# A change to a kernel

A Trainium2 kernel in raw Bass. Each change is traced through the code before it is run; then its result is given, and at the end why.

## The inputs

From the reference program:

~~~python
kernel_name = 'mk_cond_resid_d1_seqx_r4_12d635'
_drawn_inputs = setup_inputs
def setup_inputs(seed: int=0):
    np.random.seed(seed)
    _w = jnp.asarray
    def _rec_inputs():
        import jax
        import jax.numpy as jnp
        _rk = jax.random.key(seed)
        x = -7.109e-05 + 0.9999 * jax.random.normal(jax.random.fold_in(_rk, 1), (32, 64, 1024), jnp.float32)
        _lenS = 64 - jax.random.randint(jax.random.fold_in(_rk, 7), (32,), 0, max(1, 64 // 4) + 1, jnp.int32)
        _lenS2 = 64 - jax.random.randint(jax.random.fold_in(_rk, 8), (32,), 0, max(1, 64 // 4) + 1, jnp.int32)
        condB_scale = 0.000342416 + 0.0128191 * jax.random.normal(jax.random.fold_in(_rk, 11), (32,), jnp.float32)
        itok_Bx4096x4096_0_255 = jax.random.randint(jax.random.fold_in(_rk, 12), (32, 1024, 1024), 0, 64, jnp.int32)
        condB_wscale = jax.random.uniform(jax.random.fold_in(_rk, 13), (32,), jnp.float32, 0.0, 0.00091742)
        itok_Bx4096_0_255 = jax.random.randint(jax.random.fold_in(_rk, 15), (32, 1024), 0, 64, jnp.int32)
        condB_bscale = jax.random.uniform(jax.random.fold_in(_rk, 16), (32,), jnp.float32, 0.0, 0.000800939)
        return (x, condB_scale, itok_Bx4096x4096_0_255, condB_wscale, itok_Bx4096_0_255, condB_bscale, _lenS)
    x, condB_scale, itok_Bx4096x4096_0_255, condB_wscale, itok_Bx4096_0_255, condB_bscale, _lenS = _rec_inputs()
    def _L0_cond_setup():
        import jax, jax.numpy as jnp
        import numpy as np
        key = jax.random.key(seed)
        ks = jax.random.split(key, 10)
        N, OUT, IN = (8, 1024, 1024)
        B, S = (8, 512)
        return {'x': jax.random.normal(ks[0], (B, S, IN), dtype=jnp.float32), 'weight': jax.random.normal(ks[1], (OUT, IN), dtype=jnp.float32) * 0.02, 'bias': jax.random.normal(ks[2], (OUT,), dtype=jnp.float32) * 0.02, 'scale': jax.random.normal(ks[3], (N,), dtype=jnp.float32) * 0.01, 'wq': jax.random.randint(ks[4], (N, OUT, IN), 0, 64, dtype=jnp.int32), 'wscale': jax.random.uniform(ks[5], (N,), dtype=jnp.float32) * 0.001, 'wzp': jax.random.randint(ks[6], (N,), 0, 64, dtype=jnp.int32), 'bq': jax.random.randint(ks[7], (N, OUT), 0, 64, dtype=jnp.int32), 'bscale': jax.random.uniform(ks[8], (N,), dtype=jnp.float32) * 0.001, 'bzp': jax.random.randint(ks[9], (N,), 0, 64, dtype=jnp.int32)}
    _L0_cond_all = _L0_cond_setup()
    _L0_cond_in = {k: v for k, v in _L0_cond_all.items() if k in ('weight', 'bias')}
    del _L0_cond_all
    return {'x': x, 'condB_scale': condB_scale, 'itok_Bx4096x4096_0_255': itok_Bx4096x4096_0_255, 'condB_wscale': condB_wscale, 'itok_Bx4096_0_255': itok_Bx4096_0_255, 'condB_bscale': condB_bscale, '_lenS': _lenS, 'L0_cond_weight': _L0_cond_in['weight'], 'L0_cond_bias': _L0_cond_in['bias']}
def setup_inputs(seed=0):
    import zlib
    import numpy as np
    out = dict(_drawn_inputs(seed))
    spreads = {}
    factors = {'condB_scale': 38.424,
     'condB_wscale': 200.0,
     'condB_bscale': 200.0,
     'L0_cond_weight': 200.0,
     'L0_cond_bias': 200.0}
    for name, (base, spread) in spreads.items():
        noise = np.random.default_rng([zlib.crc32(name.encode()), seed]).standard_normal(out[name].shape)
        drawn = base * np.exp(spread * noise) if base else spread * noise
        out[name] = jnp.asarray(drawn.astype(out[name].dtype))
    for name, factor in factors.items():
        out[name] = (out[name] * factor).astype(out[name].dtype)
    return out
~~~

## The kernel

This version passes the check below.

~~~python
from contextlib import ExitStack
import concourse.bass as bass
from concourse import mybir
ALU = mybir.AluOpType
ACT = mybir.ActivationFunctionType
AX = mybir.AxisListType
F32 = mybir.dt.float32
I32 = mybir.dt.int32
P = 128
F = 4
G = P // F
R = 4
H = P // 2
V = 6
LATE = 4
BANK = 512
BIG = 4
RING = 5
X_TILE = 4
def cond_linear_residual(nc: bass.Bass, x, scale, wq, wscale, bq, bscale, zp, weight, bias, out):
    N, OUT, IN = wq.shape
    TOK = x.shape[0] * x.shape[1]
    KT = IN // P
    TT = TOK // P
    QT = BANK // P
    Q = TT // QT
    NB = OUT // P
    SLOT = 2 * IN
    NF = N // F
    BLOCKS = OUT // P - V // 2
    TILES = BLOCKS * NF
    COLS = BLOCKS * P
    PAIRS = Q // 2
    assert Q == 4 and N % F == 0 and TT % X_TILE == 0 and NF > RING + 1 and P == R * G and H == 2 * G and V > 3
    x_rows = x.rearrange("b s k -> (b s) k").rearrange("(p t) k -> p t k", t=TT)
    out_rows = out.rearrange("b s o -> (b s) o").rearrange("(p t) o -> p t o", t=TT)
    ctx = ExitStack()
    with ctx:
        def sb(name, shape, dt=F32):
            return ctx.enter_context(nc.sbuf_tensor(name, shape, dt))
        def sem(name):
            return ctx.enter_context(nc.semaphore(name))
        ring = sb("ring", [P, BIG, 2, SLOT], I32)
        xT = sb("xT", [P, KT, TOK])
        wgt = sb("wgt", [P, IN])
        folded = sb("folded", [P, 2, BANK])
        WT = sb("WT", [P, KT * P])
        yT = sb("yT", [P, BANK])
        y = sb("y", [P, TT, OUT])
        ident = sb("ident", [P, P])
        fold = sb("fold", [P, G])
        group = sb("group", [P, F])
        coef_f = sb("coef_f", [P, NF])
        zp_sum = sb("zp_sum", [P, 1])
        b_cols = sb("b_cols", [P, 3])
        b_coef = sb("b_coef", [P, F])
        b_col = sb("b_col", [P, BLOCKS + V])
        acc = ctx.enter_context(nc.psum_tensor("acc", [P, Q, BANK], F32))
        turn = ctx.enter_context(nc.psum_tensor("turn", [P, 4, BANK], F32))
        tile_loaded = [sem(f"tile_loaded{s}") for s in range(BIG)]
        small_loaded = [sem(f"small_loaded{s}") for s in range(RING)]
        x_loaded = [sem(f"x_loaded{i}") for i in range(TT // X_TILE)]
        wgt_loaded = sem("wgt_loaded")
        stage_loaded = sem("stage_loaded")
        coefs_loaded = sem("coefs_loaded")
        bias_loaded = sem("bias_loaded")
        bscale_loaded = sem("bscale_loaded")
        zeroed = sem("zeroed")
        picked = sem("picked")
        ident_ready = sem("ident_ready")
        resid_in_wgt = sem("resid_in_wgt")
        stage_zeroed = sem("stage_zeroed")
        resid_added = sem("resid_added")
        setup = sem("setup")
        row_ready = sem("row_ready")
        coef_spread = sem("coef_spread")
        coef_ready = sem("coef_ready")
        b_rows_ready = sem("b_rows_ready")
        b_done = sem("b_done")
        b_taken = sem("b_taken")
        x_turned = sem("x_turned")
        xT_ready = sem("xT_ready")
        summed = sem("summed")
        wgt_read = sem("wgt_read")
        w_added = sem("w_added")
        w_folded = sem("w_folded")
        w_turned = sem("w_turned")
        last_multiplied = sem("last_multiplied")
        half_folded = sem("half_folded")
        half_ready = sem("half_ready")
        WT_ready = sem("WT_ready")
        bank_done = sem("bank_done")
        yT_ready = sem("yT_ready")
        y_turned = sem("y_turned")
        banks_free = sem("banks_free")
        stored = sem("stored")
        block = ctx.enter_context(nc.Block())
        BC = OUT // F
        b_rows = folded[:, 0, 0:BC]
        bq_rows = folded[:, 0, BC:2 * BC].bitcast(I32)
        bias_row = WT[0:1, 0:OUT]
        pick = yT[:, 0:P].rearrange("p (a c) -> p a c", a=F)
        def in_row(at, width):
            return yT[0:1, P + at * N:P + at * N + width]
        scale_row, wscale_row, bscale_row = in_row(0, N), in_row(1, N), in_row(2, N)
        zp_row = in_row(3, N).bitcast(I32)
        zp_terms = in_row(4, N)
        coef_row = in_row(5, N + 1)
        b_spread = folded[0:1, 1, 0:3 * N * F].rearrange("p (i n f) -> p i n f", i=3, n=N)
        ones_row = folded[0:1, 1, 3 * N * F:3 * N * F + P]
        coef = acc[:, Q - 1, 0:N + 1]
        b_spread_to = acc[:, Q - 1, 2 * N:2 * N + 3]
        def x_turn(t):
            return turn[:, t % 2 * 2:t % 2 * 2 + 2, :].rearrange("p s f -> p (s f)")
        PART = R * IN // TT
        def big_tile(t):
            return ring[:, t % BIG, :, :].rearrange("p h f -> p (h f)")
        def parted(tile):
            return tile.rearrange("p (t f) -> p t f", f=PART)
        block_W = y[:, :, OUT - PART:OUT]
        def block_W_half(j, h):
            at = (j * IN + h * BANK) // PART
            return y[:, at:at + BANK // PART, OUT - PART:OUT]
        def block_WT():
            return WT[:, :].rearrange("k (j o) -> k j o", o=P)
        def banks_of(n):
            return n * Q
        def halves_of(n):
            return n * 2
        BANKS = banks_of(BLOCKS)
        HALVES = halves_of(BLOCKS)
        first_free = TILES % BIG
        small_places = [(first_free, 0), ((first_free + 1) % BIG, 0), ((first_free + 1) % BIG, 1),
                        ((first_free + 2) % BIG, 0), ((first_free + 2) % BIG, 1)]
        stage = ring[:, first_free, 1, :].bitcast(F32)
        def W(v):
            return ring[:, (first_free + 3) % BIG, v % 2, :].bitcast(F32)
        last_product = W(V)
        def half_of(pairs, s):
            return pairs.rearrange("p (r k) -> p r k", r=2)[:, :, s * (IN // 2):(s + 1) * (IN // 2)]
        def small_tile(s):
            place, half = small_places[s % RING]
            return ring[:, place, half, :]
        def unit_WT(v):
            return (WT if v % 2 else wgt)[:, 0:KT * H].rearrange("k (j o) -> k j o", o=H)
        def unit_yT(b):
            return wgt[:, KT * H:KT * H + BANK] if b else yT[:, :]
        def y_bank(v, b):
            at = COLS + v * H
            return y[:, 2 * b * QT:2 * (b + 1) * QT, at:at + H].rearrange("p (h t) o -> p t h o", h=2)
        def bank(v, b):
            return v % 2 * PAIRS + b
        def as_bank(v, b):
            return acc[:, bank(v, b), :].rearrange("p (t h o) -> p t h o", h=2, o=H)
        def last_bank(q):
            return (bank(V - 1, 0) + q) % Q
        def last_yT(q):
            return unit_yT(q % 2)[:, 0:BANK // 2]
        def last_turned(q):
            return acc[:, last_bank(q), 0:BANK // 2].rearrange("p (t h o) -> p t h o", h=2, o=H)
        def last_y(q):
            return y[:, q * QT:(q + 1) * QT, OUT - H:OUT].rearrange("p (h t) o -> p t h o", h=2)
        def last_added(s):
            return turn[:, (V - 1 + s) % 2, 0:BANK // 2]
        def last_folded(s):
            return folded[:, 0, s * BANK // 2:(s + 1) * BANK // 2]
        def last_w_turned(s):
            return turn[:, 2 + (V - 1 + s) % 2, 0:BANK // 2].rearrange("k (j r c) -> k j r c", r=2, c=G)
        def last_WT(s):
            return unit_WT(V - 1)[:, s * KT // 2:(s + 1) * KT // 2, :].rearrange("k j (c r) -> k j r c", r=2)
        def unit_rows(v):
            return slice(COLS + v * H, COLS + (v + 1) * H)
        @block.sync
        def _(sp):
            for i in range(TT // X_TILE):
                sp.dma_start(y[:, i * X_TILE:(i + 1) * X_TILE, :], x_rows[:, i * X_TILE:(i + 1) * X_TILE, :]
                             ).then_inc(x_loaded[i], 16)
            for t in range(TILES):
                n, i = t // NF, t % NF
                if t >= BIG:
                    sp.wait_ge(summed, t - BIG + 1)
                sp.dma_start(big_tile(t),
                             wq[i:N:NF, n * P:(n + 1) * P, :].rearrange("a (c r) k -> c a (r k)", r=R)
                             ).then_inc(tile_loaded[t % BIG], 16)
                if n and i == BIG - 1:
                    sp.wait_ge(wgt_read, n)
                    sp.dma_start(wgt[:, :], weight[n * P:(n + 1) * P, :]).then_inc(wgt_loaded, 16)
            def load_stage(v):
                sp.dma_start(stage[0:P:F, :], weight[unit_rows(v), :].rearrange("(c r) k -> c (r k)", r=2)
                             ).then_inc(stage_loaded, 16)
            for s in range(V * NF):
                v, i = s // NF, s % NF
                sp.wait_ge(summed, TILES + s - RING + 1 if s >= RING else TILES - BIG + 1 + (s + 1) // 2)
                sp.dma_start(small_tile(s), wq[i:N:NF, unit_rows(v), :].rearrange("a (c r) k -> c a (r k)", r=2)
                             ).then_inc(small_loaded[s % RING], 16)
                if s == 0:
                    sp.wait_ge(stage_zeroed, 1)
                    load_stage(0)
                if i == RING and v + 1 < V:
                    sp.wait_ge(summed, TILES + v * NF + 1)
                    load_stage(v + 1)
            sp.wait_ge(banks_free, BANKS + (V - 2) * PAIRS)
            sp.dma_start(out_rows[:, :, 0:OUT - P], y[:, :, 0:OUT - P]).then_inc(stored, 16)
            for q in range(Q):
                sp.wait_ge(banks_free, BANKS + (V - 1) * PAIRS + q + 1)
                sp.dma_start(out_rows[:, q * QT:(q + 1) * QT, OUT - P:],
                             y[:, q * QT:(q + 1) * QT, OUT - P:]).then_inc(stored, 16)
            sp.wait_ge(stored, 16 * (1 + Q))
        @block.gpsimd
        def _(pool):
            nc.gpsimd.memset(ident[:, :], 0.0).then_inc(zeroed, 1)
            nc.gpsimd.memset(pick, 0.0).then_inc(zeroed, 1)
            nc.gpsimd.memset(ones_row[:, :], 1.0).then_inc(row_ready, 1)
            pool.wait_ge(zeroed, 2)
            nc.gpsimd.affine_select(out=ident[:, :], in_=ident[:, :], compare_op=ALU.not_equal, fill=1.0,
                                    base=0, pattern=[[-1, P]], channel_multiplier=1).then_inc(ident_ready, 1)
            for a in range(F):
                nc.gpsimd.affine_select(out=pick[:, a, :], in_=pick[:, a, :], compare_op=ALU.not_equal, fill=1.0,
                                        base=-a, pattern=[[-F, G]], channel_multiplier=1).then_inc(picked, 1)
            pool.wait_ge(ident_ready, 1)
            for n in range(BLOCKS):
                pool.wait_ge(wgt_loaded, 16 * (n + 1))
                diag = wgt[:, n * P:(n + 1) * P]
                nc.gpsimd.tensor_tensor(diag, diag, ident[:, :], ALU.add).then_inc(resid_in_wgt, 1)
            pool.wait_ge(summed, TILES - BIG + 1)
            nc.gpsimd.memset(stage[:, :], 0.0).then_inc(stage_zeroed, 1)
            for v in range(V):
                pool.wait_ge(stage_loaded, 16 * (v + 1))
                for r in range(2):
                    at = r * IN + COLS + v * H + r
                    diag = stage[:, at:at + H - 1:2]
                    nc.gpsimd.tensor_tensor(diag, diag, ident[:, 0:P:F], ALU.add).then_inc(resid_added, 1)
        @block.vector
        def _(dve):
            dve.wait_ge(picked, F)
            nc.vector.reduce_sum(fold[:, :], pick.rearrange("p a c -> p c a"), axis=AX.X).then_inc(setup, 1)
            nc.vector.reduce_sum(group[:, :], pick, axis=AX.X).then_inc(setup, 1)
            dve.wait_ge(coefs_loaded, 3 * 16)
            nc.vector.tensor_tensor(coef_row[:, 0:N], scale_row[:, :], wscale_row[:, :], ALU.mult).then_inc(row_ready, 1)
            nc.vector.tensor_tensor(zp_terms[:, :], scale_row[:, :], zp_row[:, :], ALU.mult).then_inc(setup, 1)
            dve.wait_ge(setup, 3)
            nc.vector.reduce_sum(coef_row[:, N:N + 1], zp_terms[:, :], axis=AX.X).then_inc(row_ready, 1)
            dve.wait_ge(bscale_loaded, 16)
            for i, row in enumerate((scale_row, bscale_row, zp_row)):
                nc.vector.tensor_copy(b_spread[:, i, :, :],
                                      row[:, :].rearrange("p (n f) -> p n f", f=1).to_broadcast([1, N, F])
                                      ).then_inc(row_ready, 1)
            dve.wait_ge(coef_spread, 1)
            nc.vector.tensor_scalar(coef_f[:, :], coef[:, 0:NF], group[:, 0:1], None, ALU.mult).then_inc(coef_ready, 1)
            nc.vector.tensor_copy(zp_sum[:, :], coef[:, N:N + 1]).then_inc(setup, 1)
            for a in range(1, F):
                dve.wait_ge(coef_ready, a)
                nc.vector.scalar_tensor_tensor(
                    out=coef_f[:, :], in0=coef[:, a * NF:(a + 1) * NF], scalar=group[:, a:a + 1], in1=coef_f[:, :],
                    op0=ALU.mult, op1=ALU.add).then_inc(coef_ready, 1)
            dve.wait_ge(coef_ready, F)
            dve.wait_ge(setup, 4)
            def bias_rows():
                nc.vector.tensor_copy(b_cols[:, :], b_spread_to).then_inc(setup, 1)
                dve.wait_ge(setup, 5)
                nc.vector.tensor_scalar(b_coef[:, :], group[:, :], b_cols[:, 0:1], None, ALU.mult).then_inc(b_rows_ready, 1)
                dve.wait_ge(bias_loaded, 2 * 16)
                nc.vector.tensor_scalar(b_rows, bq_rows, b_cols[:, 1:2], b_cols[:, 2:3],
                                        ALU.mult, ALU.add).then_inc(b_rows_ready, 1)
            for t in range(TILES):
                n, i = t // NF, t % NF
                if t == BIG - 1:
                    bias_rows()
                if i == 0:
                    if n:
                        dve.wait_ge(w_added, halves_of(n))
                    else:
                        dve.wait_ge(x_turned, TT)
                    dve.wait_ge(tile_loaded[t % BIG], 16 * (t // BIG + 1))
                    nc.vector.tensor_scalar(block_W, parted(big_tile(t)), coef_f[:, 0:1], None,
                                            ALU.mult).then_inc(summed, 1)
                else:
                    dve.wait_ge(tile_loaded[t % BIG], 16 * (t // BIG + 1))
                    dve.wait_ge(summed, t)
                    nc.vector.scalar_tensor_tensor(out=block_W, in0=parted(big_tile(t)), scalar=coef_f[:, i:i + 1],
                                                   in1=block_W, op0=ALU.mult, op1=ALU.add).then_inc(summed, 1)
            for s in range(V * NF - 1):
                v, i = s // NF, s % NF
                part = W(v)
                if i == 0:
                    dve.wait_ge(resid_added, 2 * (v + 1))
                    if v >= 2:
                        dve.wait_ge(w_added, HALVES + v - 1)
                    else:
                        dve.wait_ge(summed, TILES)
                dve.wait_ge(small_loaded[s % RING], 16 * (s // RING + 1))
                if i:
                    dve.wait_ge(summed, TILES + s)
                nc.vector.scalar_tensor_tensor(
                    out=part, in0=small_tile(s), scalar=coef_f[:, i:i + 1],
                    in1=part if i else stage[:, :], op0=ALU.mult, op1=ALU.add).then_inc(summed, 1)
            s = V * NF - 1
            dve.wait_ge(w_added, HALVES + V - 1)
            dve.wait_ge(small_loaded[s % RING], 16 * (s // RING + 1))
            for h in range(2):
                nc.vector.tensor_scalar(half_of(last_product, h), half_of(small_tile(s), h),
                                        coef_f[:, NF - 1:NF], None, ALU.mult).then_inc(last_multiplied, 1)
            dve.wait_ge(w_added, HALVES + V + 1)
            nc.vector.tensor_scalar(last_folded(1), last_added(1), zp_sum[:, 0:1], None, ALU.add).then_inc(half_folded, 1)
            dve.wait_ge(w_turned, HALVES + V + 1)
            nc.vector.tensor_copy(last_WT(1), last_w_turned(1)).then_inc(half_ready, 1)
            for q in range(Q):
                dve.wait_ge(y_turned, BANKS + (V - 1) * PAIRS + q + 1)
                nc.vector.tensor_copy(last_y(q), last_turned(q)).then_inc(banks_free, 1)
        @block.tensor
        def _(pe):
            pe.wait_ge(ident_ready, 1)
            for t in range(TT):
                if t == X_TILE:
                    pe.wait_ge(row_ready, 6)
                    for i in range(3):
                        nc.tensor.matmul(b_spread_to[:, i:i + 1], b_spread[:, i, :, :].rearrange("p n f -> p (n f)"),
                                         ones_row[:, 0:1], start=True, stop=True)
                    nc.tensor.matmul(coef, ones_row[:, :], coef_row[:, :], start=True, stop=True).then_inc(coef_spread, 1)
                if t % X_TILE == 0:
                    pe.wait_ge(x_loaded[t // X_TILE], 16)
                if t >= 2:
                    pe.wait_ge(xT_ready, t - 1)
                for k in range(KT):
                    mm = nc.tensor.transpose(x_turn(t)[:, k * P:(k + 1) * P],
                                             y[:, t, k * P:(k + 1) * P], ident[:, :])
                mm.then_inc(x_turned, 1)
            pe.wait_ge(b_rows_ready, 2)
            def bias_of(to, first):
                rows = to.shape[0]
                f, at = first // BC, first % BC
                nc.tensor.matmul(to, b_rows[:, at:at + rows], b_coef[:, f:f + 1], start=True, stop=False)
                return nc.tensor.matmul(to, bias_row[:, first:first + rows], ones_row[:, 0:1], start=False, stop=True)
            for n in range(BLOCKS):
                bias_of(acc[:, 0, n:n + 1], n * P)
            for v in range(V):
                for p0 in range(0, P, H):
                    mm = bias_of(acc[p0:p0 + H, 0, BLOCKS + v:BLOCKS + v + 1], COLS + v * H)
            mm.then_inc(b_done, 1)
            pe.wait_ge(xT_ready, TT)
            pe.wait_ge(setup, 1)
            def add_wgt(n):
                pe.wait_ge(resid_in_wgt, n + 1)
                for h in range(2):
                    if n:
                        pe.wait_ge(w_folded, halves_of(n - 1) + h + 1)
                    for j in range(R):
                        mm = nc.tensor.matmul(turn[j * G:(j + 1) * G, h, :], ident[:, j:P:R],
                                              wgt[:, h * BANK:(h + 1) * BANK], start=True, stop=False)
                mm.then_inc(wgt_read, 1)
            def add_block(n):
                pe.wait_ge(summed, (n + 1) * NF)
                for h in range(2):
                    for j in range(R):
                        mm = nc.tensor.matmul(turn[j * G:(j + 1) * G, h, :], fold[:, :], block_W_half(j, h),
                                              start=False, stop=True)
                    mm.then_inc(w_added, 1)
            def turn_block(n):
                for h in range(2):
                    pe.wait_ge(w_folded, halves_of(n) + h + 1)
                    if n:
                        pe.wait_ge(WT_ready, halves_of(n - 1) + h + 1)
                    for m in range(KT // 2):
                        mm = nc.tensor.transpose(turn[:, 2 + h, m * P:(m + 1) * P], folded[:, h, m * P:(m + 1) * P],
                                                 ident[:, :])
                    mm.then_inc(w_turned, 1)
            def block_back(n, q):
                pe.wait_ge(yT_ready, banks_of(n) + q + 1)
                for t in range(QT):
                    mm = nc.tensor.transpose(acc[:, q, t * P:(t + 1) * P], yT[:, t * P:(t + 1) * P], ident[:, :])
                mm.then_inc(y_turned, 1)
            def keep_warm(n):
                pe.wait_ge(summed, (n + 2) * NF - 1)
                pe.wait_ge(banks_free, banks_of(n) + 1)
                for k in range(4):
                    nc.tensor.matmul(acc[:, 0, :], xT[:, k, 0:P], xT[:, k, 0:BANK], start=True, stop=True)
            def add_w(v):
                pe.wait_ge(summed, TILES + (v + 1) * NF)
                pe.wait_ge(w_folded, HALVES + v - 1)
                for j in range(4):
                    rows = W(v)[:, j % 2 * IN:(j % 2 + 1) * IN].rearrange("p (m h k) -> p h m k", h=2, k=P)
                    mm = nc.tensor.matmul(turn[j * G:(j + 1) * G, v % 2, :], fold[:, :], rows[:, j // 2, :, :],
                                          start=True, stop=True)
                mm.then_inc(w_added, 1)
            def turn_w(v):
                pe.wait_ge(w_folded, HALVES + v + 1)
                pe.wait_ge(WT_ready, HALVES + v - 1)
                for m in range(KT // 2):
                    mm = nc.tensor.transpose(turn[:, 2 + v % 2, m * P:(m + 1) * P], folded[:, 0, m * P:(m + 1) * P],
                                             ident[:, :])
                mm.then_inc(w_turned, 1)
            def turn_back(v, b):
                pe.wait_ge(yT_ready, BANKS + v * PAIRS + b + 1)
                for t in range(QT):
                    mm = nc.tensor.transpose(acc[:, bank(v, b), t * P:(t + 1) * P],
                                             unit_yT(b)[:, t * P:(t + 1) * P], ident[:, :])
                mm.then_inc(y_turned, 1)
            def add_last():
                v = V - 1
                pe.wait_ge(w_folded, HALVES + v)
                pe.wait_ge(summed, TILES + V * NF - 1)
                for s in range(2):
                    add_half(W(v), s, start=True, stop=False)
                for s in range(2):
                    pe.wait_ge(last_multiplied, s + 1)
                    add_half(last_product, s, start=False, stop=True).then_inc(w_added, 1)
            def add_half(of, s, start, stop):
                for j in range(4):
                    rows = of[:, j % 2 * IN:(j % 2 + 1) * IN].rearrange("p (m h k) -> p h m k", h=2, k=P)
                    mm = nc.tensor.matmul(last_added(s)[j * G:(j + 1) * G, :], fold[:, :],
                                          rows[:, j // 2, 2 * s:2 * s + 2, :], start=start, stop=stop)
                return mm
            def turn_last():
                for s in range(2):
                    if s == 0:
                        pe.wait_ge(w_folded, HALVES + V)
                    else:
                        pe.wait_ge(half_folded, 1)
                    for m in range(2):
                        mm = nc.tensor.transpose(turn[:, 2 + (V - 1 + s) % 2, m * P:(m + 1) * P],
                                                 last_folded(s)[:, m * P:(m + 1) * P], ident[:, :])
                    mm.then_inc(w_turned, 1)
            add_wgt(0)
            add_block(0)
            turn_block(0)
            pe.wait_ge(b_taken, 1)
            for n in range(BLOCKS):
                for q in range(Q):
                    if n + 1 == BLOCKS and q == Q - 1:
                        add_w(0)
                    if n:
                        pe.wait_ge(banks_free, banks_of(n - 1) + q + 1)
                    for k in range(KT):
                        if q == 0 and k % (KT // 2) == 0:
                            pe.wait_ge(WT_ready, halves_of(n) + k // (KT // 2) + 1)
                        mm = nc.tensor.matmul(acc[:, q, :], block_WT()[:, k, :], xT[:, k, q * BANK:(q + 1) * BANK],
                                              start=(k == 0), stop=(k == KT - 1))
                    mm.then_inc(bank_done, 1)
                    if q:
                        block_back(n, q - 1)
                if n + 1 < BLOCKS:
                    add_wgt(n + 1)
                    block_back(n, Q - 1)
                    if n + 2 == BLOCKS:
                        keep_warm(n)
                    add_block(n + 1)
                    turn_block(n + 1)
                else:
                    turn_w(0)
                    block_back(n, Q - 1)
            for v in range(V - 1):
                pe.wait_ge(WT_ready, HALVES + v + 1)
                for b in range(PAIRS):
                    pe.wait_ge(banks_free, BANKS + (v - 2) * PAIRS + b + 1)
                    for k in range(KT):
                        if v + 1 < LATE and b and k == KT // 2:
                            add_w(v + 1)
                            turn_back(v, 0)
                        for h in range(2):
                            at = (2 * b + h) * BANK
                            mm = nc.tensor.matmul(acc[h * H:(h + 1) * H, bank(v, b), :], unit_WT(v)[:, k, :],
                                                  xT[:, k, at:at + BANK], start=(k == 0), stop=(k == KT - 1))
                    mm.then_inc(bank_done, 1)
                if v + 1 < LATE:
                    turn_w(v + 1)
                    turn_back(v, 1)
                elif v + 2 < V:
                    add_w(v + 1)
                    turn_back(v, 0)
                    turn_w(v + 1)
                    turn_back(v, 1)
                else:
                    add_last()
                    turn_back(v, 0)
                    turn_last()
                    turn_back(v, 1)
            def back(q):
                pe.wait_ge(yT_ready, BANKS + (V - 1) * PAIRS + q + 1)
                for t in range(QT // 2):
                    mm = nc.tensor.transpose(acc[:, last_bank(q), t * P:(t + 1) * P],
                                             last_yT(q)[:, t * P:(t + 1) * P], ident[:, :])
                mm.then_inc(y_turned, 1)
            pe.wait_ge(WT_ready, HALVES + V)
            for q in range(Q):
                pe.wait_ge(banks_free, BANKS + (V - 3 if q < PAIRS else V - 2) * PAIRS + q % PAIRS + 1)
                for k in range(KT):
                    if q == 0 and k == KT // 2:
                        pe.wait_ge(half_ready, 1)
                    for h in range(2):
                        at = q * BANK + h * (BANK // 2)
                        mm = nc.tensor.matmul(acc[h * H:(h + 1) * H, last_bank(q), 0:BANK // 2],
                                              unit_WT(V - 1)[:, k, :], xT[:, k, at:at + BANK // 2],
                                              start=(k == 0), stop=(k == KT - 1))
                mm.then_inc(bank_done, 1)
                if q:
                    back(q - 1)
            back(Q - 1)
        @block.scalar
        def _(act):
            def row(v):
                return v.rearrange("(a n) -> a n", a=1)
            act.dma_start(scale_row[:, :], row(scale)).then_inc(coefs_loaded, 16)
            act.dma_start(wscale_row[:, :], row(wscale)).then_inc(coefs_loaded, 16)
            act.dma_start(zp_row[:, :], row(zp)).then_inc(coefs_loaded, 16)
            act.dma_start(bscale_row[:, :], row(bscale)).then_inc(bscale_loaded, 16)
            act.dma_start(wgt[:, :], weight[0:P, :]).then_inc(wgt_loaded, 16)
            act.dma_start(bq_rows, bq.rearrange("n (f k) -> (n f) k", f=F)).then_inc(bias_loaded, 16)
            act.dma_start(bias_row, row(bias)).then_inc(bias_loaded, 16)
            for t in range(TT):
                act.wait_ge(x_turned, t + 1)
                nc.scalar.copy(xT[:, :, t * P:(t + 1) * P],
                               x_turn(t).rearrange("k (j p) -> k j p", p=P)).then_inc(xT_ready, 1)
            act.wait_ge(b_done, 1)
            nc.scalar.copy(b_col[:, :], acc[:, 0, 0:BLOCKS + V]).then_inc(b_taken, 1)
            act.wait_ge(b_taken, 1)
            act.wait_ge(setup, 4)
            def take_folded_block(n):
                for h in range(2):
                    act.wait_ge(w_added, halves_of(n) + h + 1)
                    if n:
                        act.wait_ge(w_turned, halves_of(n - 1) + h + 1)
                    nc.scalar.activation(folded[:, h, :], turn[:, h, :], ACT.Identity,
                                         bias=zp_sum[:, 0:1]).then_inc(w_folded, 1)
            def take_block(n):
                for h in range(2):
                    act.wait_ge(w_turned, halves_of(n) + h + 1)
                    nc.scalar.copy(
                        block_WT()[:, h * KT // 2:(h + 1) * KT // 2, :].rearrange("k j (c r) -> k j r c", r=R),
                        turn[:, 2 + h, :].rearrange("k (j r c) -> k j r c", r=R, c=G)).then_inc(WT_ready, 1)
            def take_block_product(n, q):
                act.wait_ge(bank_done, banks_of(n) + q + 1)
                if n or q:
                    act.wait_ge(y_turned, banks_of(n) + q)
                nc.scalar.activation(yT[:, :], acc[:, q, :], ACT.Identity, bias=b_col[:, n:n + 1]).then_inc(yT_ready, 1)
            def take_block_result(n, q):
                act.wait_ge(y_turned, banks_of(n) + q + 1)
                nc.scalar.copy(y[:, q * QT:(q + 1) * QT, n * P:(n + 1) * P],
                               acc[:, q, :].rearrange("p (t o) -> p t o", o=P)).then_inc(banks_free, 1)
            def take_folded(v):
                act.wait_ge(w_added, HALVES + v + 1)
                act.wait_ge(w_turned, HALVES + v)
                nc.scalar.activation(folded[:, 0, :], turn[:, v % 2, :], ACT.Identity,
                                     bias=zp_sum[:, 0:1]).then_inc(w_folded, 1)
            def take_w(v):
                act.wait_ge(w_turned, HALVES + v + 1)
                nc.scalar.copy(unit_WT(v).rearrange("k j (c r) -> k j r c", r=2),
                               turn[:, 2 + v % 2, :].rearrange("k (j r c) -> k j r c", r=2, c=G)).then_inc(WT_ready, 1)
            def take_product(v, b):
                act.wait_ge(bank_done, BANKS + v * PAIRS + b + 1)
                act.wait_ge(y_turned, BANKS + ((v - 1) * PAIRS + b + 1 if v else 0))
                nc.scalar.activation(unit_yT(b), acc[:, bank(v, b), :], ACT.Identity,
                                     bias=b_col[:, BLOCKS + v:BLOCKS + v + 1]).then_inc(yT_ready, 1)
            def take_result(v, b):
                act.wait_ge(y_turned, BANKS + v * PAIRS + b + 1)
                nc.scalar.copy(y_bank(v, b), as_bank(v, b)).then_inc(banks_free, 1)
            take_folded_block(0)
            take_block(0)
            for n in range(BLOCKS):
                take_block_product(n, 0)
                for q in range(1, Q - 1):
                    take_block_product(n, q)
                    take_block_result(n, q - 1)
                if n + 1 == BLOCKS:
                    take_folded(0)
                take_block_product(n, Q - 1)
                if n + 1 == BLOCKS:
                    take_w(0)
                take_block_result(n, Q - 2)
                take_block_result(n, Q - 1)
                if n + 1 < BLOCKS:
                    take_folded_block(n + 1)
                    take_block(n + 1)
            for v in range(V - 1):
                take_product(v, 0)
                if v + 1 < LATE:
                    take_folded(v + 1)
                    take_product(v, 1)
                    take_w(v + 1)
                elif v + 2 < V:
                    take_product(v, 1)
                    take_folded(v + 1)
                    take_w(v + 1)
                else:
                    take_product(v, 1)
                    act.wait_ge(w_added, HALVES + V)
                    act.wait_ge(w_turned, HALVES + V - 1)
                    nc.scalar.activation(last_folded(0), last_added(0), ACT.Identity,
                                         bias=zp_sum[:, 0:1]).then_inc(w_folded, 1)
                    act.wait_ge(w_turned, HALVES + V)
                    nc.scalar.copy(last_WT(0), last_w_turned(0)).then_inc(WT_ready, 1)
                take_result(v, 0)
                take_result(v, 1)
            for q in range(Q):
                act.wait_ge(y_turned, BANKS + ((V - 1) * PAIRS + q - 1 if q >= 2 else (V - 2) * PAIRS + q + 1))
                act.wait_ge(bank_done, BANKS + (V - 1) * PAIRS + q + 1)
                nc.scalar.activation(last_yT(q), acc[:, last_bank(q), 0:BANK // 2], ACT.Identity,
                                     bias=b_col[:, BLOCKS + V - 1:BLOCKS + V]).then_inc(yT_ready, 1)
_INS = ['x', 'condB_scale', 'itok_Bx4096x4096_0_255', 'condB_wscale', 'itok_Bx4096_0_255', 'condB_bscale',
        '_lenS', 'L0_cond_weight', 'L0_cond_bias']
_OUTS = [((32, 64, 1024), 'float32')]
def kernel(**inputs):
    import numpy as _np
    import concourse.bacc as _bacc
    from concourse import mybir as _mybir
    from concourse.bass_utils import run_bass_kernel_spmd as _run
    nc = _bacc.Bacc("TRN2", target_bir_lowering=False, num_devices=1)
    arrays, args = {}, []
    for name in _INS:
        a = _np.ascontiguousarray(inputs[name])
        arrays[f"in_{name}_dram"] = a
        args.append(nc.dram_tensor(f"in_{name}_dram", a.shape, _mybir.dt.from_np(a.dtype), kind="ExternalInput").ap())
    for i, (shape, dtype) in enumerate(_OUTS):
        dt = _mybir.dt.from_np(_np.dtype(dtype))
        args.append(nc.dram_tensor(f"out_{i}_dram", shape, dt, kind="ExternalOutput").ap())
    cond_linear_residual(nc, *args)
    r = _run(nc, [arrays], core_ids=[0])
    got = tuple(r.results[0][f"out_{i}_dram"] for i in range(len(_OUTS)))
    return got[0]
~~~

## The check

Each version is built for the chip and then run in the instruction-level simulator with its race detector on. The run must end, and the outputs must be finite and agree with the reference within bounds. A version can fail by a data race, a semaphore race, a deadlock, NaN or inf, wrong values, a read of memory that it has not written, or a refusal by the build. The simulator fills memory that was never written with NaN and refuses most reads of bytes that still belong to an earlier tile.

## Change 1, to the kernel above

~~~diff
--- before.py
+++ after.py
@@ -11,7 +11,7 @@
 G = P // F
 R = 4
 H = P // 2
-V = 6
+V = 8
 LATE = 4
 BANK = 512
 BIG = 4
@@ -93,6 +93,7 @@
         yT_ready = sem("yT_ready")
         y_turned = sem("y_turned")
         banks_free = sem("banks_free")
+        final_back = sem("final_back")
         stored = sem("stored")
         block = ctx.enter_context(nc.Block())
         BC = OUT // F
@@ -158,6 +159,12 @@
             return unit_yT(q % 2)[:, 0:BANK // 2]
         def last_turned(q):
             return acc[:, last_bank(q), 0:BANK // 2].rearrange("p (t h o) -> p t h o", h=2, o=H)
+        def final_half(of, s):
+            return of[:, s * P:(s + 1) * P]
+        def final_turned(s):
+            return turn[:, s, 0:P].rearrange("p (h o) -> p h o", h=2)
+        def final_y(s):
+            return y[:, (Q - 1) * QT:, OUT - H:OUT].rearrange("p (h t) o -> p t h o", h=2)[:, s, :, :]
         def last_y(q):
             return y[:, q * QT:(q + 1) * QT, OUT - H:OUT].rearrange("p (h t) o -> p t h o", h=2)
         def last_added(s):
@@ -199,13 +206,23 @@
                 if i == RING and v + 1 < V:
                     sp.wait_ge(summed, TILES + v * NF + 1)
                     load_stage(v + 1)
+            def store(q, start, stop):
+                sp.dma_start(out_rows[:, q * QT:(q + 1) * QT, start:stop],
+                             y[:, q * QT:(q + 1) * QT, start:stop]).then_inc(stored, 16)
             sp.wait_ge(banks_free, BANKS + (V - 2) * PAIRS)
-            sp.dma_start(out_rows[:, :, 0:OUT - P], y[:, :, 0:OUT - P]).then_inc(stored, 16)
-            for q in range(Q):
-                sp.wait_ge(banks_free, BANKS + (V - 1) * PAIRS + q + 1)
-                sp.dma_start(out_rows[:, q * QT:(q + 1) * QT, OUT - P:],
-                             y[:, q * QT:(q + 1) * QT, OUT - P:]).then_inc(stored, 16)
-            sp.wait_ge(stored, 16 * (1 + Q))
+            store(2, 0, OUT - P)
+            store(1, 0, OUT - P)
+            sp.wait_ge(banks_free, BANKS + (V - 1) * PAIRS)
+            store(3, 0, OUT - H)
+            sp.wait_ge(banks_free, BANKS + (V - 1) * PAIRS + 1)
+            store(0, 0, OUT)
+            sp.wait_ge(banks_free, BANKS + (V - 1) * PAIRS + 2)
+            store(1, OUT - P, OUT)
+            sp.wait_ge(banks_free, BANKS + (V - 1) * PAIRS + 3)
+            store(2, OUT - P, OUT)
+            sp.wait_ge(banks_free, BANKS + (V - 1) * PAIRS + 5)
+            store(3, OUT - H, OUT)
+            sp.wait_ge(stored, 7 * 16)
         @block.gpsimd
         def _(pool):
             nc.gpsimd.memset(ident[:, :], 0.0).then_inc(zeroed, 1)
@@ -304,9 +321,14 @@
             nc.vector.tensor_scalar(last_folded(1), last_added(1), zp_sum[:, 0:1], None, ALU.add).then_inc(half_folded, 1)
             dve.wait_ge(w_turned, HALVES + V + 1)
             nc.vector.tensor_copy(last_WT(1), last_w_turned(1)).then_inc(half_ready, 1)
-            for q in range(Q):
+            def take_last(q):
                 dve.wait_ge(y_turned, BANKS + (V - 1) * PAIRS + q + 1)
                 nc.vector.tensor_copy(last_y(q), last_turned(q)).then_inc(banks_free, 1)
+            take_last(0)
+            take_last(1)
+            take_last(2)
+            dve.wait_ge(final_back, 1)
+            nc.vector.tensor_copy(final_y(0), final_turned(0)).then_inc(banks_free, 1)
         @block.tensor
         def _(pe):
             pe.wait_ge(ident_ready, 1)
@@ -494,7 +516,11 @@
                 mm.then_inc(bank_done, 1)
                 if q:
                     back(q - 1)
-            back(Q - 1)
+            pe.wait_ge(WT_ready, HALVES + V)
+            pe.wait_ge(half_folded, 1)
+            for s in range(2):
+                pe.wait_ge(yT_ready, BANKS + (V - 1) * PAIRS + Q + s)
+                nc.tensor.transpose(turn[:, s, 0:P], final_half(last_yT(Q - 1), s), ident[:, :]).then_inc(final_back, 1)
         @block.scalar
         def _(act):
             def row(v):
@@ -593,8 +619,12 @@
             for q in range(Q):
                 act.wait_ge(y_turned, BANKS + ((V - 1) * PAIRS + q - 1 if q >= 2 else (V - 2) * PAIRS + q + 1))
                 act.wait_ge(bank_done, BANKS + (V - 1) * PAIRS + q + 1)
-                nc.scalar.activation(last_yT(q), acc[:, last_bank(q), 0:BANK // 2], ACT.Identity,
-                                     bias=b_col[:, BLOCKS + V - 1:BLOCKS + V]).then_inc(yT_ready, 1)
+                for s in range(1 if q + 1 < Q else 2):
+                    part = slice(s * P, (s + 1) * P) if q + 1 == Q else slice(0, BANK // 2)
+                    nc.scalar.activation(last_yT(q)[:, part], acc[:, last_bank(q), part], ACT.Identity,
+                                         bias=b_col[:, BLOCKS + V - 1:BLOCKS + V]).then_inc(yT_ready, 1)
+            act.wait_ge(final_back, 2)
+            nc.scalar.copy(final_y(1), final_turned(1)).then_inc(banks_free, 1)
 _INS = ['x', 'condB_scale', 'itok_Bx4096x4096_0_255', 'condB_wscale', 'itok_Bx4096_0_255', 'condB_bscale',
         '_lenS', 'L0_cond_weight', 'L0_cond_bias']
 _OUTS = [((32, 64, 1024), 'float32')]
~~~

### Trace

**Step 1. The diff in order.**
- `V = 8`: BLOCKS goes 5 to 4, TILES 40 to 32, COLS 640 to 512, HALVES 10 to 8, BANKS 20 to 16. Small units run 0..7.
- `final_back`: a new semaphore.
- `final_half`, `final_turned`, `final_y`: views of `last_yT(3)`, `turn` banks 0 and 1, and the last quarter of `y`.
- SP: five stores become seven. Waits on `banks_free` are at BANKS+12, +14, +15, +16, +17 and +19, and `stored` is awaited at 112.
- DVE: `take_last` for q = 0..2, then half 0 of q = 3 after `final_back` 1.
- PE: `back(3)` becomes two transposes into `turn` banks 0 and 1, each incrementing `final_back`.
- ACT: the last activation splits in two, and a copy of half 1 after `final_back` 2 increments `banks_free`.

**Step 2. V = 8, shapes and slots.** KT=8, NF=8, QT=4, PAIRS=2. `first_free` = 32 % 4 = 0, as 40 % 4 was. Units cover columns 512+64v, and v=7 ends at 1024. The stage diagonal for v=7, r=1 starts at 1024+512+448+1 = 1985 and its slice stops at 2048, inside SLOT. `b_col` has 12 columns, and the bias matmuls fill `acc[:, 0, 0:12]` before its copy. `block_W` uses columns 768..1023 of `y`. Blocks write only 0..511, and units reach 768 long after the last `add_block`. Big tile 28 sits in slot 0. The stage memset waits for `summed` 29, so that tile has been consumed.

**Step 3. Parity of the last unit.** V-1 = 7 is odd, as 5 was. `W(V)` is W(0)'s half, last used by unit 6. DVE waits `w_added` HALVES+V-1 = 15, which is 8 from blocks plus add_w(0..6), so unit 6 has been read. `add_last` waits `w_folded` 15 and `summed` 32+63 = 95, and DVE issues 63 small sums. The counts agree.

**Step 4. Does the `elif` branch survive running for v = 3, 4, 5?** Take v=4. PE finishes the products of 4, then add_w(5), turn_back(4,0), turn_w(5), turn_back(4,1). ACT does product(4,0), product(4,1), folded(5), take_w(5), then the results.
- add_w(5) waits `w_folded` 12: take_folded(3) has released bank 1.
- turn_w(5) waits `w_folded` 14, which take_folded(5) gives after `w_added` 14 and `w_turned` 13. There is no cycle.
- take_w(5) overwrites WT, last used by unit 3. ACT has already waited for `bank_done` of unit 4, and the Trainium skill's TensorE page says matmuls complete in program order, so unit 3 is finished.
- take_product(5,b) waits `y_turned` 16+8+b+1, which is turn_back(4,b).
- Unit 5's matmuls wait `banks_free` 16+6+b+1, which is take_result(3,b).

v=5 then v=6 repeats this. The repeated branch closes.

**Step 5. The new PSUM use.** `last_added(s)` is bank (7+s)%2: half 0 in bank 1 and half 1 in bank 0. Before the new transposes PE waits `WT_ready` HALVES+V, which follows ACT's read of bank 1, and `half_folded` 1, which is DVE's read of bank 0. Then PE writes bank 0; DVE reads it after `final_back` 1 while PE writes bank 1. Different banks do not collide. ACT reads bank 1 after `final_back` 2. The transposes are fp32, and both readers have PSUM access.

**Step 6. The indices of the last quarter.** `last_yT(3)` is 256 columns of `wgt`. ACT writes columns 0:128, then 128:256. `yT_ready` is 16+14 = 30 before the last unit, and q=0..2 add 3. PE waits 30+4 for s=0 and 30+5 for s=1: the first and the second half. Transposing half s gives tokens on partitions and h*64+o along columns, viewed as `(h o)`. `final_y(s)` picks t=s out of `(h t)`, so token index 12+2h+s receives the right values. ACT's wait for q=3 is `y_turned` 30+2: back(1), the earlier reader of that buffer, is finished.

**Step 7. The stores, on the intended count.** `banks_free` is 16 after blocks and 16+14 = 30 after units 0..6. At 28, units 0..5 are in place, covering columns to 896 = OUT-P, so stores 2 and 1 of 0:896 are sound. At 30, quarter 3 to 960 is sound. The intention is 31 for take_last(0), 32 for take_last(1), 33 for take_last(2), and 35 for both halves. The stores together cover every column once, and seven times 16 is 112.

**Step 8. Can another increment satisfy 31, 32 or 33?** `banks_free` now has two incrementing engines in the tail:
- DVE: `take_last(0)`, `(1)`, `(2)`, then `final_y(0)`.
- ACT: `nc.scalar.copy(final_y(1), final_turned(1)).then_inc(banks_free, 1)` after `act.wait_ge(final_back, 2)`.

What holds ACT's copy behind DVE's `take_last(2)`? `final_back` 2 comes from PE. PE's waits there are `WT_ready`, `half_folded` 1 and `yT_ready` 34 and 35. `half_folded` is given by DVE before `half_ready` and every `take_last`. `yT_ready` comes from ACT, whose q=3 wait is `y_turned` 32, an increment by PE's back(1). PE's matmuls for q=3 wait `banks_free` 16+12+1+1 = 30, which the units supply. No link of this chain needs any `take_last` to finish.

**Step 9. Following it with values.** Let DVE have completed take_last(0) and (1): the count is 32. PE has issued back(2) and both final transposes, and `final_back` is 2. DVE is slow in take_last(2), and ACT's copy finishes first: the count is 33. SP passes `banks_free >= BANKS + 14 + 3` and issues `store(2, OUT-P, OUT)` while `last_y(2)` is still being written. The same substitution can meet 31 or 32. The overview page of the Trainium skill says engines run in parallel and synchronize only through semaphores, so queue position gives no order between DVE and ACT here. Only the wait for 35 is unambiguous, since it needs all five increments.

**Step 10. Did the older handover have this flaw?** ACT's take_result(6,1) precedes its `yT_ready` increments on the strict-FIFO ACT queue; back(0) needs those, and take_last(0) needs back(0). ACT's and DVE's increments were thus in sequence. ACT's new last copy breaks that.

**Step 11. Weighing.** Shapes, PSUM banks, buffer reuse and progress close. The fault is that intermediate `banks_free` waits can be met by either DVE's or ACT's increment. Under usual timing take_last(2) probably finishes first and the values come out right, so wrong data or an actual overlapping store is only possible. The ambiguity of the wait itself is there on every schedule. The forecast is a semaphore race on `banks_free`, with the resulting data race on `y` as the second candidate.

Verdict before the run: it fails with a semaphore race (chance of passing: 10 in 100).

### Result

The version failed with a semaphore race.

~~~text
SemaphoreRace: Activation (I-2027) increments semaphore 145:banks_free from 34 to 35 and is not ordered after SP (I-272)'s wait for it >= 31, which can be met by DVE (I-668) (incremented it to 31) and also by this update: on hardware the wait may pass after either.
~~~

## Trying a fix

Step 8 found this fault: the message's increment from 34 to 35 is ACT's copy into `final_y(1)`, and SP's wait for 31 is the one before `store(0, 0, OUT)`. ACT's completion needs its own semaphore, which also cures 32 and 33 and leaves both final copies concurrent.

~~~diff
--- before.py
+++ after.py
@@ -95,4 +95,5 @@
         banks_free = sem("banks_free")
         final_back = sem("final_back")
+        final_taken = sem("final_taken")
         stored = sem("stored")
         block = ctx.enter_context(nc.Block())
@@ -221,5 +222,6 @@
             sp.wait_ge(banks_free, BANKS + (V - 1) * PAIRS + 3)
             store(2, OUT - P, OUT)
-            sp.wait_ge(banks_free, BANKS + (V - 1) * PAIRS + 5)
+            sp.wait_ge(banks_free, BANKS + (V - 1) * PAIRS + 4)
+            sp.wait_ge(final_taken, 1)
             store(3, OUT - H, OUT)
             sp.wait_ge(stored, 7 * 16)
@@ -625,5 +627,5 @@
                                          bias=b_col[:, BLOCKS + V - 1:BLOCKS + V]).then_inc(yT_ready, 1)
             act.wait_ge(final_back, 2)
-            nc.scalar.copy(final_y(1), final_turned(1)).then_inc(banks_free, 1)
+            nc.scalar.copy(final_y(1), final_turned(1)).then_inc(final_taken, 1)
 _INS = ['x', 'condB_scale', 'itok_Bx4096x4096_0_255', 'condB_wscale', 'itok_Bx4096_0_255', 'condB_bscale',
         '_lenS', 'L0_cond_weight', 'L0_cond_bias']
~~~

After 30, only DVE increments `banks_free`, to 31, 32, 33 and 34 in its queue order, and `back(0)` places those after ACT's last unit result. The final store waits for 34 and for `final_taken` 1, so both halves have landed. The new risks are one more semaphore and a fault in the eight-unit schedule or in the reuse of `turn` that the first error hid. The counts and banks recheck cleanly, so a pass is likely. Chance of passing: 91 in 100.

The patched version passed the check.

The pass confirms that no race remains on `banks_free` and that the seven stores end with right values; the patched version was not run on a chip. The patch cures the fault and gives up nothing of the change: both final copies can still overlap. "ACT's completion needs its own semaphore" is too strong: with the increment left on `banks_free`, a wait in ACT for `banks_free` 33 before its copy would also put it after every increment that the waits for 31, 32 and 33 count. The two final copies could still overlap, but ACT's copy would then have to wait for `take_last(2)`. That version was not run.

## Why change 1 failed

For a wait for at least a count, an uncounted increment is safe when it is ordered after the wait, or after the increments that the wait counted. This is the semaphore rule that the check applies. ACT's last copy was ordered after neither for the waits for 31, 32 and 33.

Before the change, all the tail increments were DVE's, in its own order and after ACT's take_result calls, so each wait had one possible set of increments.

A chip could store stale `y`: the overview page of the Trainium skill says that engines synchronize only through semaphores. That outcome was not run.

The trace in hindsight. The forecast was right. Step 8 decided it, by finding that no link to ACT's last copy needs a `take_last`; step 9 turned that into early stores.

Step 4 is false in "v=5 then v=6 repeats this": at v=6, `elif v + 2 < V` tests 8 < 8, so the else branch with `add_last` runs; only v=3, 4 and 5 take the `elif`.

Step 9 is false in "Only the wait for 35 is unambiguous": the waits for 28 and 30 are too, since all 30 earlier increments precede `take_last(0)` and ACT's last copy.

Step 10 names `take_result(6,1)`, which is the changed kernel's call; in the older kernel, with V = 6, the call is `take_result(4,1)`, and the order it argues is the same.

The result confirms the doubt about 31. The second candidate, the data race on `y`, was not reported; it would have the same cause, and the patched version shows none.

To carry over. When a change gives a counted semaphore an increment from another engine, check for each intermediate wait whether the new increment can arrive before the one that the wait is meant to count.
